# A change to a kernel

A Trainium2 kernel in Tile. Each change is traced through the code before it is run; then its result is given, and at the end why.

## The inputs

The reference program's inputs, by name, type and shape:

~~~text
L0_attn_hidden_states: float32 [8, 512, 128]
L0_attn_Wq: float32 [128, 128]
L0_attn_bq: float32 [128]
L0_attn_Wk: float32 [128, 128]
L0_attn_bk: float32 [128]
L0_attn_Wv: float32 [128, 128]
L0_attn_bv: float32 [128]
L0_attn_Wo: float32 [128, 128]
L0_attn_bo: float32 [128]
L0_attn_lambda_q1: float32 [16]
L0_attn_lambda_k1: float32 [16]
L0_attn_lambda_q2: float32 [16]
L0_attn_lambda_k2: float32 [16]
L0_attn_ln_w: float32 [128]
L0_attn_ln_b: float32 [128]
L0_ffn_W1: float32 [8, 128, 512]
L0_ffn_b1: float32 [8, 512]
L0_ffn_W2: float32 [8, 512, 128]
L0_ffn_b2: float32 [8, 128]
~~~

## The kernel

This version passes the check below.

~~~python
from collections import deque
from contextlib import ExitStack
import concourse.bass as bass
import concourse.tile as tile
from concourse import bass_utils, mybir
from concourse.masks import make_identity
from concourse._compat import with_exitstack
F32 = mybir.dt.float32
F16 = mybir.dt.float16
BF = mybir.dt.bfloat16
I32 = mybir.dt.int32
AF = mybir.ActivationFunctionType
ALU = mybir.AluOpType
AX = mybir.AxisListType
PSUM = bass.MemoryType.PSUM
P = 128
NB = 8
S = 512
D = 128
NH = 8
HD = 16
NJ = 4
NT = NB * NJ
E = 8
FF = 512
NFC = FF // P
EPS = 1e-5
LAMBDA_INIT = 0.8
NU = (NT * P + E * (P - 1)) // P
NUP = 40
XS = 256.0
WS = 256.0
HS = XS * WS
RW2 = FF
RB1 = RW2 + FF
RCC = RB1 + 2 * NFC
REC = RCC + D
@with_exitstack
def kernel_body(
    ctx: ExitStack,
    tc: tile.TileContext,
    x, Wq, bq, Wk, bk, Wv, bv, Wo, bo, lq1, lk1, lq2, lk2, ln_w, ln_b,
    W1, b1, W2, b2, out,
):
    nc = tc.nc
    scr_q = nc.dram_tensor("scr_q", [NB, 6, P, S], BF, kind="Internal").ap()
    scr_k = nc.dram_tensor("scr_k", [NB, 6, P, S], BF, kind="Internal").ap()
    scr_m = nc.dram_tensor("scr_m", [2 * NB, 2, 4 * NJ, P], BF, kind="Internal").ap()
    scr_s = nc.dram_tensor("scr_s", [NB, P, NJ, D], F32, kind="Internal").ap()
    scr_x = nc.dram_tensor("scr_x", [NT * P, D], F32, kind="Internal").ap()
    scr_y = nc.dram_tensor("scr_y", [NU * P, D], F32, kind="Internal").ap()
    scr_e = nc.dram_tensor("scr_e", [E + 1, P, REC], F32, kind="Internal").ap()
    cst = ctx.enter_context(tc.tile_pool(name="cst", bufs=1))
    res = ctx.enter_context(tc.tile_pool(name="res", bufs=1))
    wk2 = ctx.enter_context(tc.tile_pool(name="wk2", bufs=2))
    wk3 = ctx.enter_context(tc.tile_pool(name="wk3", bufs=3))
    epool = ctx.enter_context(tc.tile_pool(name="epool", bufs=8))
    wpool = ctx.enter_context(tc.tile_pool(name="wpool", bufs=3))
    p_sc = ctx.enter_context(tc.tile_pool(name="p_sc", bufs=2, space=PSUM))
    p_mx = ctx.enter_context(tc.tile_pool(name="p_mx", bufs=2, space=PSUM))
    p_av = ctx.enter_context(tc.tile_pool(name="p_av", bufs=1, space=PSUM))
    p_h = ctx.enter_context(tc.tile_pool(name="p_h", bufs=1, space=PSUM))
    p_m = ctx.enter_context(tc.tile_pool(name="p_m", bufs=2, space=PSUM))
    def mtile(name, shape=None, dt=F32):
        return p_m.tile(shape or [P, 512], dt, tag="m", name=name)
    def const(name, shape, dt=F32):
        return cst.tile(shape, dt, tag=name, name=name)
    xt = {}
    def load_x(b):
        xt[b] = wk3.tile([P, NJ, D], F32, tag="xin", name=f"xin{b}", bufs=4)
        nc.sync.dma_start(xt[b], x[b].rearrange("(p j) d -> p j d", j=NJ))
    load_x(0)
    wq_sb = const("wq_sb", [P, D])
    wk_sb = const("wk_sb", [P, D])
    wv_sb = const("wv_sb", [P, D])
    wo_sb = const("wo_sb", [P, D])
    nc.scalar.dma_start(wq_sb, Wq)
    nc.scalar.dma_start(wk_sb, Wk)
    qkb = const("qkb", [P, 2])
    nc.scalar.dma_start(qkb[:, 0:1], bq.rearrange("(p o) -> p o", o=1))
    nc.scalar.dma_start(qkb[:, 1:2], bk.rearrange("(p o) -> p o", o=1))
    lam_in = const("lam_in", [P, 4, HD])
    for i, l in enumerate((lq1, lk1, lq2, lk2)):
        nc.scalar.dma_start(lam_in[:, i, :], l.partition_broadcast(P))
    nc.scalar.dma_start(wv_sb, Wv)
    bv_bc = const("bv_bc", [P, D])
    nc.scalar.dma_start(bv_bc, bv.partition_broadcast(P))
    load_x(1)
    nc.sync.dma_start(wo_sb, Wo)
    lnwb = const("lnwb", [P, 2])
    nc.sync.dma_start(lnwb[:, 0:1], ln_w.rearrange("(p o) -> p o", o=1))
    nc.sync.dma_start(lnwb[:, 1:2], ln_b.rearrange("(p o) -> p o", o=1))
    bo_bc = const("bo_bc", [P, D])
    nc.sync.dma_start(bo_bc, bo.partition_broadcast(P))
    for b in range(2, 4):
        load_x(b)
    b1row = const("b1row", [E * NFC, P])
    nc.sync.dma_start(b1row, b1.rearrange("e (c p) -> (e c) p", p=P))
    ident = const("ident", [P, P])
    make_identity(nc, ident)
    ident16 = const("ident16", [P, P], BF)
    nc.vector.tensor_copy(ident16, ident)
    iota_i = const("iota_i", [P, P], I32)
    nc.gpsimd.iota(iota_i, pattern=[[1, P]], base=0, channel_multiplier=0)
    iota_f = const("iota_f", [P, P])
    nc.vector.tensor_copy(iota_f, iota_i)
    iota_b = const("iota_b", [P, P], BF)
    nc.vector.tensor_copy(iota_b, iota_i)
    pid_i = const("pid_i", [P, 1], I32)
    nc.gpsimd.iota(pid_i, pattern=[[0, 1]], base=0, channel_multiplier=1)
    pid_f = const("pid_f", [P, 1])
    nc.vector.tensor_copy(pid_f, pid_i)
    upper = const("upper", [P, P], BF)
    nc.vector.tensor_scalar(upper, iota_f, pid_f, None, op0=ALU.is_gt)
    ones16 = const("ones16", [P, P], BF)
    nc.vector.memset(ones16, 1.0)
    mhalf = const("mhalf", [P, NT])
    nc.gpsimd.memset(mhalf, -0.5)
    wqp = const("wqp", [P, HD, NH])
    wkp = const("wkp", [P, HD, NH])
    nc.vector.tensor_scalar(
        wqp, wq_sb.rearrange("p (h d) -> p d h", d=HD), 0.25, None, op0=ALU.mult
    )
    nc.vector.tensor_copy(wkp, wk_sb.rearrange("p (h d) -> p d h", d=HD))
    wqp = wqp.rearrange("p d h -> p (d h)")
    wkp = wkp.rearrange("p d h -> p (d h)")
    identp = const("identp", [P, HD, NH])
    nc.vector.tensor_copy(identp, ident.rearrange("p (h d) -> p d h", d=HD))
    pb = mtile("ps_b")
    nc.tensor.matmul(
        pb[:, :2], lhsT=identp.rearrange("p d h -> p (d h)"), rhs=qkb, start=True, stop=True
    )
    qkbp = const("qkbp", [P, 2])
    nc.vector.tensor_scalar(qkbp[:, 0:1], pb[:, 0:1], 0.25, None, op0=ALU.mult)
    nc.vector.tensor_copy(qkbp[:, 1:2], pb[:, 1:2])
    lprod = const("lprod", [P, 2, HD])
    for i in range(2):
        nc.vector.tensor_mul(lprod[:, i, :], lam_in[:, 2 * i, :], lam_in[:, 2 * i + 1, :])
    lsum = const("lsum", [P, 2])
    nc.vector.tensor_reduce(lsum, lprod, AX.X, ALU.add)
    lexp = const("lexp", [P, 2])
    nc.scalar.activation(lexp, lsum, AF.Exp)
    nlam = const("nlam", [P, 1])
    nc.vector.tensor_sub(nlam, lexp[:, 1:2], lexp[:, 0:1])
    nc.vector.tensor_scalar(nlam, nlam, LAMBDA_INIT, None, op0=ALU.subtract)
    wvm = const("wvm", [P, D // 2])
    nc.vector.scalar_tensor_tensor(
        wvm, wv_sb[:, D // 2:], nlam, wv_sb[:, :D // 2], op0=ALU.mult, op1=ALU.add
    )
    bvm = const("bvm", [P, D // 2])
    nc.vector.scalar_tensor_tensor(
        bvm, bv_bc[:, D // 2:], nlam, bv_bc[:, :D // 2], op0=ALU.mult, op1=ALU.add
    )
    NST = 3
    qst = [const(f"qst{i}", [P, NH, S], BF) for i in range(NST)]
    kst = [const(f"kst{i}", [P, NH, S], BF) for i in range(NST)]
    vag = [const(f"vag{i}", [P, NJ, 4, 32]) for i in range(NB)]
    def fixed(b):
        nc.gpsimd.memset(vag[b][:, :, :, 17:32], 0.0)
        nc.gpsimd.memset(vag[b][:, :, :, 16:17], 1.0)
    for t in kst:
        nc.vector.memset(t[96:98], 1.0)
    def rstd_of(mv, n, tag):
        ve = wk3.tile([P, n], F32, tag="ve" + tag, name="ve" + tag)
        nc.vector.tensor_scalar(ve, mv[:, :, 1], EPS, None, op0=ALU.add)
        r = wk3.tile([P, n], F32, tag="rs" + tag, name="rs" + tag)
        nc.gpsimd.tensor_tensor(r, ve, mhalf[:, :n], op=ALU.pow)
        return r
    def norm_tiles(src, dst, tag, first):
        st = wk3.tile([P, NJ, 6], F32, tag="st" + tag, name="st" + tag)
        mv = wk3.tile([P, NJ, 2], F32, tag="mv" + tag, name="mv" + tag)
        for j in range(NJ):
            nc.vector.bn_stats(st[:, j, :], src[:, j, :])
        for j in range(NJ):
            nc.vector.bn_aggr(mv[:, j, :], st[:, j, :])
        r = rstd_of(mv, NJ, tag)
        nm = wk3.tile([P, NJ], F32, tag="nm" + tag, name="nm" + tag)
        nc.vector.tensor_scalar(nm, mv[:, :, 0], -1.0, None, op0=ALU.mult)
        for j in range(NJ):
            eng = nc.vector if first else nc.gpsimd
            eng.tensor_scalar(
                dst[:, j, :], src[:, j, :], nm[:, j:j + 1], r[:, j:j + 1],
                op0=ALU.add, op1=ALU.mult,
            )
    s01 = const("s01", [P, NT])
    def layer_norm(b):
        if b + 3 < NB and b > 0:
            load_x(b + 3)
        xs = xt.pop(b)
        xn = epool.tile([P, NJ, D], F32, tag="e", name=f"xn{b}")
        norm_tiles(xs, xn, "x", b == 0)
        nc.vector.tensor_tensor(
            s01[:, b * NJ:(b + 1) * NJ], xn[:, :, 0], xn[:, :, 1], op=ALU.add
        )
        nc.sync.dma_start(
            scr_x[b * NJ * P:(b + 1) * NJ * P].rearrange("(j p) d -> p j d", p=P),
            xn,
        )
        return xn
    def prep(b, xn):
        tr = mtile(f"ps_t{b}")
        for j in range(NJ):
            nc.tensor.transpose(tr[:, j * P:(j + 1) * P], xn[:, j, :], ident)
        xT = wk2.tile([P, S], F32, tag="xT", name=f"xT{b}")
        nc.scalar.copy(xT, tr)
        yield
        for w, bi, scr in ((wqp, 0, scr_q), (wkp, 1, scr_k)):
            ps = mtile(f"ps_qk{b}_{bi}")
            nc.tensor.matmul(ps, lhsT=w, rhs=xT, start=True, stop=True)
            pl = wk2.tile([P, 3, S], BF, tag="pl", name=f"pl{b}_{bi}")
            r1 = wk2.tile([P, S], F32, tag="r1", name=f"r1{b}_{bi}")
            nc.scalar.activation(pl[:, 0, :], ps, AF.Identity, bias=qkbp[:, bi:bi + 1])
            nc.vector.scalar_tensor_tensor(
                r1, ps, qkbp[:, bi:bi + 1], pl[:, 0, :], op0=ALU.add, op1=ALU.subtract
            )
            nc.gpsimd.tensor_scalar(
                pl[:, 1, :], r1, 1.0, 0.0, op0=ALU.mult, op1=ALU.add
            )
            nc.gpsimd.tensor_tensor(pl[:, 2, :], r1, pl[:, 1, :], op=ALU.subtract)
            yield
            pick = (0, 0, 0, 1, 1, 2) if bi == 0 else (0, 1, 2, 0, 1, 0)
            sv = scr[b].rearrange("t p s -> p t s")
            if bi == 0:
                nc.sync.dma_start(sv[:, 0:3, :], pl[:, 0:1, :].to_broadcast([P, 3, S]))
                nc.sync.dma_start(sv[:, 3:5, :], pl[:, 1:2, :].to_broadcast([P, 2, S]))
                nc.sync.dma_start(sv[:, 5:6, :], pl[:, 2:3, :])
            else:
                nc.sync.dma_start(sv[:, 0:3, :], pl)
                nc.sync.dma_start(sv[:, 3:5, :], pl[:, 0:2, :])
                nc.sync.dma_start(sv[:, 5:6, :], pl[:, 0:1, :])
            yield
        pv = mtile(f"ps_v{b}")
        for j in range(NJ):
            nc.tensor.matmul(
                pv[:, j * 64:(j + 1) * 64], lhsT=xT[:, j * P:(j + 1) * P], rhs=wvm,
                start=True, stop=True,
            )
        nc.vector.tensor_tensor(
            vag[b][:, :, :, 0:HD],
            pv[:, :NJ * 64].rearrange("p (j h d) -> p j h d", j=NJ, d=HD),
            bvm.rearrange("p (h d) -> p h d", d=HD).unsqueeze(1).to_broadcast([P, NJ, 4, HD]),
            op=ALU.add,
        )
        fixed(b)
        yield
    def load_stacks(b):
        for dst, scr in ((qst, scr_q), (kst, scr_k)):
            nc.sync.dma_start(
                dst[b % NST][0:96].rearrange("p h s -> p (h s)"),
                scr[b].rearrange("t (d h) s -> (t d) (h s)", h=NH),
            )
    def rowmax(gm):
        b, g = gm // 2, gm % 2
        qs, ks = qst[b % NST], kst[b % NST]
        mx = wk2.tile([P, 4 * NJ], F32, tag="mx", name=f"mx{gm}")
        for h in range(4 * g, 4 * g + 4):
            for j in range(NJ):
                ps = p_mx.tile([P, S], F32, tag="mx", name=f"ps_mx{b}_{h}_{j}")
                nc.tensor.matmul(
                    ps, lhsT=qs[0:96, h, j * P:(j + 1) * P], rhs=ks[0:96, h, :],
                    start=True, stop=True,
                )
                i = (h % 4) * NJ + j
                nc.vector.tensor_reduce(mx[:, i:i + 1], ps, AX.X, ALU.max)
                if h % 4 == 3 and j == NJ - 1:
                    break
                yield
        nm = wk2.tile([P, 2, 4 * NJ], BF, tag="nmx", name=f"nmx{gm}")
        nc.vector.tensor_scalar(nm[:, 0, :], mx, -1.0, None, op0=ALU.mult)
        nc.vector.scalar_tensor_tensor(
            nm[:, 1, :], mx, -1.0, nm[:, 0, :], op0=ALU.mult, op1=ALU.subtract
        )
        tp = mtile(f"ps_nm{gm}", [P, P], BF)
        nc.tensor.transpose(tp[0:32, :], nm.rearrange("p r c -> p (r c)"), ident16)
        nt = wk2.tile([32, P], BF, tag="nt", name=f"nt{gm}")
        nc.vector.tensor_copy(nt, tp[0:32, :])
        nc.sync.dma_start(scr_m[gm].rearrange("r c p -> (r c) p"), nt)
        nc.sync.dma_start(
            qs[96:98, 4 * g:4 * g + 4, :].rearrange("p h s -> p (h s)"),
            scr_m[gm].rearrange("r c p -> r (c p)"),
        )
        yield
    aS = {}
    def attention(gm):
        b, g = gm // 2, gm % 2
        qs, ks, va = qst[b % NST], kst[b % NST], vag[b]
        if True:
            av = p_av.tile([P, S], F32, tag="av", name=f"ps_av{b}_{g}")
            for c in range(NJ):
                es = []
                for jh in range(4):
                    h = 4 * g + jh
                    ps = p_sc.tile([P, S], F32, tag="sc", name=f"ps_sc{b}_{h}_{c}")
                    nc.tensor.matmul(
                        ps, lhsT=ks[0:98, h, c * P:(c + 1) * P], rhs=qs[0:98, h, :],
                        start=True, stop=True,
                    )
                    e = epool.tile([P, S], F32, tag="e", name=f"e{b}_{h}_{c}")
                    nc.scalar.activation(e, ps, AF.Exp)
                    es.append(e)
                    yield
                for jh in range(4):
                    nc.tensor.matmul(
                        av[32 * jh:32 * jh + 32, :], lhsT=va[:, c, jh, :], rhs=es[jh],
                        start=(c == 0), stop=(c == NJ - 1), tile_position=(0, 32 * jh),
                    )
            avs = wk2.tile([P, S], F32, tag="avs", name=f"avs{b}_{g}")
            nc.scalar.copy(avs, av)
            fill.append(attn_out(b, g, avs))
    def attn_out(b, g, avs):
        tr = mtile(f"ps_a{b}_{g}")
        for j in range(NJ):
            nc.tensor.transpose(tr[:, j * P:(j + 1) * P], avs[:, j * P:(j + 1) * P], ident)
        tv = tr.rearrange("p (j h c) -> p j h c", j=NJ, c=32)
        rd = wk2.tile([P, NJ, 4], F32, tag="rd", name=f"rd{b}_{g}")
        nc.vector.reciprocal(rd, tv[:, :, :, HD])
        if g == 0:
            aS[b] = wk2.tile([P, NJ, D], F32, tag="aS", name=f"aS{b}")
        a = aS[b]
        nc.vector.tensor_tensor(
            a[:, :, g * 64:(g + 1) * 64].rearrange("p j (h d) -> p j h d", d=HD),
            tv[:, :, :, 0:HD], rd.unsqueeze(3).to_broadcast([P, NJ, 4, HD]), op=ALU.mult,
        )
        yield
        if g == 0:
            return
        an = wk2.tile([P, NJ, D], F32, tag="an", name=f"an{b}")
        norm_tiles(a, an, "a", False)
        yield
        tr = mtile(f"ps_at{b}")
        for j in range(NJ):
            nc.tensor.transpose(tr[:, j * P:(j + 1) * P], an[:, j, :], ident)
        aT = wk2.tile([P, S], F32, tag="aT", name=f"aT{b}")
        nc.scalar.copy(aT, tr)
        yield
        po = mtile(f"ps_o{b}")
        for j in range(NJ):
            nc.tensor.matmul(
                po[:, j * P:(j + 1) * P], lhsT=aT[:, j * P:(j + 1) * P], rhs=wop,
                start=True, stop=True,
            )
        s_sb = wk2.tile([P, NJ, D], F32, tag="an", name=f"s{b}")
        nc.vector.tensor_tensor(
            s_sb, po.rearrange("p (j d) -> p j d", d=D),
            bop.unsqueeze(1).to_broadcast([P, NJ, D]), op=ALU.add,
        )
        nc.sync.dma_start(scr_s[b], s_sb)
        yield
    osc = 0.5 * (1.0 - LAMBDA_INIT)
    wop = const("wop", [P, D])
    bop = const("bop", [P, D])
    def out_proj_setup():
        nc.vector.tensor_scalar(
            wop, wo_sb, lnwb[:, 0:1], osc, op0=ALU.mult, op1=ALU.mult
        )
        lb = const("lb", [P, P])
        nc.vector.tensor_scalar(
            lb, lnwb[:, 1:2].to_broadcast([P, P]), osc, None, op0=ALU.mult
        )
        ps = mtile("ps_bo")
        nc.tensor.matmul(ps[:, :D], lhsT=lb, rhs=wo_sb, start=True, stop=True)
        nc.vector.scalar_tensor_tensor(
            bop, bo_bc, 0.5, ps[:, :D], op0=ALU.mult, op1=ALU.add
        )
    nb1 = const("nb1", [P, E, NFC])
    def expert_setup():
        ps = mtile("ps_b1")
        nc.tensor.transpose(ps[:, :E * NFC], b1row, ident[:E * NFC, :E * NFC])
        nc.vector.tensor_scalar(
            nb1.rearrange("p e c -> p (e c)"), ps[:, :E * NFC], -HS, None, op0=ALU.mult
        )
        yield
        for e in range(E):
            w1 = wk2.tile([P, FF], F32, tag="f", name=f"w1in{e}")
            w2 = wk2.tile([P, NFC, D], F32, tag="th", name=f"w2in{e}")
            b2e = wk2.tile([P, 2, D], F32, tag="b2e", name=f"b2e{e}")
            nc.sync.dma_start(w1, W1[e])
            nc.sync.dma_start(w2, W2[e].rearrange("(c p) d -> p c d", p=P))
            nc.sync.dma_start(b2e[:, 0, :], b2[e].partition_broadcast(P))
            nc.sync.dma_start(b2e[:, 1, :], b2[(e + 1) % E].partition_broadcast(P))
            rec = wpool.tile([P, REC], F32, tag="w", name=f"rec{e}")
            hl = rec[:, :RW2].bitcast(F16)
            hi, lo = hl[:, 0:FF], hl[:, FF:2 * FF]
            w2s = rec[:, RW2:RB1]
            nc.scalar.activation(hi, w1, AF.Copy, scale=WS)
            nc.vector.scalar_tensor_tensor(
                lo, w1, WS, hi, op0=ALU.mult, op1=ALU.subtract
            )
            nc.gpsimd.tensor_scalar(
                w2s, w2.rearrange("p c d -> p (c d)"), 0.5 / HS, 0.0,
                op0=ALU.mult, op1=ALU.add,
            )
            nc.vector.tensor_copy(rec[:, RB1:RB1 + NFC], nb1[:, e, :])
            nc.vector.tensor_scalar(
                rec[:, RB1 + NFC:RCC], nb1[:, e, :], -1.0, None, op0=ALU.mult
            )
            nb = wk2.tile([P, NFC, P], F32, tag="aS", name=f"nb{e}")
            nc.scalar.copy(nb, nb1[:, e, :].unsqueeze(2).to_broadcast([P, NFC, P]))
            ps = mtile(f"ps_c{e}")
            for c in range(NFC):
                nc.tensor.matmul(
                    ps[:, :D], lhsT=nb[:, c, :],
                    rhs=w2s[:, c * D:(c + 1) * D],
                    start=(c == 0), stop=(c == NFC - 1),
                )
            nc.vector.tensor_tensor(
                b2e[:, 0, :], b2e[:, 0, :], b2e[:, 1, :], op=ALU.add
            )
            nc.vector.scalar_tensor_tensor(
                rec[:, RCC:], b2e[:, 0, :], 0.5, ps[:, :D], op0=ALU.mult, op1=ALU.subtract
            )
            nc.sync.dma_start(scr_e[e], rec)
            if e == 0:
                nc.sync.dma_start(scr_e[E], rec)
            yield
    inv_i = const("inv_i", [P, NUP], I32)
    pos_i = const("pos_i", [P, NT], I32)
    grp_i = const("grp_i", [P, NUP], I32)
    def floor_nonneg(src, n, tag):
        ti = const("fi" + tag, [P, n], I32)
        nc.vector.tensor_copy(ti, src)
        tf = const("ff" + tag, [P, n])
        nc.vector.tensor_copy(tf, ti)
        gt = const("fg" + tag, [P, n])
        nc.vector.tensor_tensor(gt, tf, src, op=ALU.is_gt)
        nc.vector.tensor_sub(tf, tf, gt)
        return tf
    def routing():
        sg = const("sg", [P, NT])
        nc.vector.tensor_scalar(sg, s01, 0.0, None, op0=ALU.is_ge)
        nc.vector.tensor_scalar(sg, sg, 2.0, -1.0, op0=ALU.mult, op1=ALU.add)
        ab = const("ab", [P, NT])
        nc.vector.tensor_mul(ab, s01, sg)
        fl = floor_nonneg(ab, NT, "s")
        nc.vector.tensor_mul(fl, fl, sg)
        nc.vector.tensor_scalar(fl, fl, 32.0, None, op0=ALU.add)
        h8 = const("h8", [P, NT])
        nc.vector.tensor_scalar(h8, fl, 0.125, None, op0=ALU.mult)
        f8 = floor_nonneg(h8, NT, "h")
        hm = const("hm", [P, NT])
        nc.vector.scalar_tensor_tensor(hm, f8, -8.0, fl, op0=ALU.mult, op1=ALU.add)
        oh = const("oh", [P, E, NT])
        oh16 = const("oh16", [P, E, NT], BF)
        for g in range(E):
            nc.vector.tensor_scalar(oh[:, g, :], hm, float(g), None, op0=ALU.is_equal)
        nc.vector.tensor_copy(oh16, oh)
        yield
        rank = mtile("ps_rank")
        tot = mtile("ps_tot")
        ohf = oh16.rearrange("p g t -> p (g t)")
        nc.tensor.matmul(rank[:, :E * NT], lhsT=upper, rhs=ohf, start=True, stop=True)
        nc.tensor.matmul(tot[:, :E * NT], lhsT=ones16, rhs=ohf, start=True, stop=True)
        tots = const("tots", [P, E, NT])
        nc.vector.tensor_copy(tots.rearrange("p g t -> p (g t)"), tot[:, :E * NT])
        keep = const("keep", [P, E, NT])
        nc.vector.memset(keep, 1.0)
        nc.vector.memset(keep[:, :, 0:1], 0.0)
        cum = const("cum", [P, E, NT])
        nc.vector.tensor_tensor_scan(
            cum.rearrange("p g t -> p (g t)"), keep.rearrange("p g t -> p (g t)"),
            tots.rearrange("p g t -> p (g t)"), 0.0, op0=ALU.mult, op1=ALU.add,
        )
        tl = const("tl", [P, E])
        nc.vector.tensor_scalar(
            tl, cum[:, :, NT - 1], float(P - 1), 1.0 / P, op0=ALU.add, op1=ALU.mult
        )
        nt = floor_nonneg(tl, E, "t")
        end = const("end", [P, E])
        nc.vector.tensor_tensor_scan(
            end, keep[:, 0, 1:2].to_broadcast([P, E]), nt, 0.0, op0=ALU.mult, op1=ALU.add
        )
        beg = const("beg", [P, E])
        nc.vector.tensor_sub(beg, end, nt)
        nc.vector.tensor_scalar(beg, beg, float(P), None, op0=ALU.mult)
        at = const("at", [P, E, NT])
        nc.vector.tensor_sub(at, cum, tots)
        nc.vector.tensor_tensor(
            at, at, rank[:, :E * NT].rearrange("p (g t) -> p g t", t=NT), op=ALU.add
        )
        nc.vector.tensor_tensor(
            at, at, beg.unsqueeze(2).to_broadcast([P, E, NT]), op=ALU.add
        )
        nc.vector.tensor_mul(at, at, oh)
        pos = const("pos", [P, NT])
        nc.vector.tensor_reduce(pos, at.rearrange("p g t -> p t g"), AX.X, ALU.add)
        nc.vector.tensor_copy(pos_i, pos)
        pu = const("pu", [P, NT])
        nc.vector.tensor_scalar(pu, pos, 1.0 / P, None, op0=ALU.mult)
        pu = floor_nonneg(pu, NT, "u")
        pr = const("pr", [P, NT])
        nc.vector.scalar_tensor_tensor(
            pr, pu, -float(P), pos, op0=ALU.mult, op1=ALU.add
        )
        ge = const("ge", [P, NUP, E])
        nc.vector.tensor_tensor(
            ge, iota_f[:, :NUP].unsqueeze(2).to_broadcast([P, NUP, E]),
            end.unsqueeze(1).to_broadcast([P, NUP, E]), op=ALU.is_ge,
        )
        gs = const("gs", [P, NUP])
        nc.vector.tensor_reduce(gs, ge, AX.X, ALU.add)
        nc.vector.tensor_scalar(gs, gs, float(E - 1), None, op0=ALU.min)
        nc.vector.tensor_copy(grp_i, gs)
        yield
        ps = mtile("ps_inv")
        beq = wk2.tile([P, NT, NUP], BF, tag="r1", name="beq")
        nc.vector.tensor_tensor(
            beq, iota_b[:, :NUP].unsqueeze(1).to_broadcast([P, NT, NUP]),
            pu.unsqueeze(2).to_broadcast([P, NT, NUP]), op=ALU.is_equal,
        )
        bb = wk2.tile([P, NT, 2, NUP], BF, tag="pl2", name="bb", bufs=1)
        nc.vector.tensor_tensor(
            bb[:, :, 0, :], beq, iota_b[:, :NT].unsqueeze(2).to_broadcast([P, NT, NUP]),
            op=ALU.mult,
        )
        nc.vector.tensor_scalar(bb[:, :, 1, :], beq, pid_f, None, op0=ALU.mult)
        yield
        for t in range(NT):
            A = wk3.tile([P, P], BF, tag="A", name=f"A{t}")
            nc.vector.tensor_scalar(A, iota_b, pr[:, t:t + 1], None, op0=ALU.is_equal)
            nc.tensor.matmul(
                ps[:, :2 * NUP], lhsT=A, rhs=bb[:, t].rearrange("p r u -> p (r u)"),
                start=(t == 0), stop=(t == NT - 1),
            )
            if t % 8 == 7:
                yield
        iv = const("iv", [P, 2, NUP])
        nc.vector.tensor_copy(iv.rearrange("p r u -> p (r u)"), ps[:, :2 * NUP])
        ivf = const("ivf", [P, NUP])
        nc.vector.scalar_tensor_tensor(
            ivf, iv[:, 0, :], float(P), iv[:, 1, :], op0=ALU.mult, op1=ALU.add
        )
        nc.vector.tensor_copy(inv_i, ivf)
        yield
    slots = {}
    def slot_load(u):
        xg = wk3.tile([P, D], F32, tag="xg", name=f"xg{u}", bufs=4)
        nc.gpsimd.indirect_dma_start(
            out=xg, out_offset=None, in_=scr_x,
            in_offset=bass.IndirectOffsetOnAxis(ap=inv_i[:, u:u + 1], axis=0),
        )
        w = wpool.tile([P, 2, REC], F32, tag="w", name=f"w{u}")
        r = nc.sync.value_load(grp_i[0:1, u:u + 1], min_val=0, max_val=E - 1)
        nc.sync.dma_start(
            w, scr_e[bass.ds(r, 2)].rearrange("e p f -> p e f")
        )
        slots[u] = (xg, w)
    def slot(u):
        if u == 0:
            slot_load(0)
            slot_load(1)
        if u + 2 < NU:
            slot_load(u + 2)
        xg, w = slots.pop(u)
        tr = mtile(f"ps_x{u}")
        nc.tensor.transpose(tr[:, :P], xg, ident)
        xf = wk2.tile([P, P], F32, tag="xf", name=f"xf{u}")
        nc.scalar.activation(xf, tr[:, :P], AF.Copy, scale=XS)
        xh = wk2.tile([P, 2, P], F16, tag="xh", name=f"xh{u}")
        nc.gpsimd.tensor_scalar(xh[:, 0, :], xf, 1.0, 0.0, op0=ALU.mult, op1=ALU.add)
        nc.gpsimd.tensor_tensor(xh[:, 1, :], xf, xh[:, 0, :], op=ALU.subtract)
        yield
        hid = []
        w1 = w[:, :, :RW2].bitcast(F16)
        for e in range(2):
            ph = p_h.tile([P, FF], F32, tag="h", name=f"ps_h{u}_{e}")
            for c in range(NFC):
                for n, (wi, xi) in enumerate(((0, 0), (0, 1), (1, 0))):
                    nc.tensor.matmul(
                        ph[:, c * P:(c + 1) * P],
                        lhsT=w1[:, e, wi * FF + c * P:wi * FF + (c + 1) * P],
                        rhs=xh[:, xi, :], start=(n == 0), stop=(n == 2),
                    )
                if c == 1:
                    yield
            hd = wk2.tile([P, NFC, P], F32, tag="hd", name=f"hd{u}_{e}", bufs=3)
            if e == 0:
                nbs = w[:, 0, RB1:RB1 + NFC]
                nc.vector.tensor_tensor(
                    hd, ph.rearrange("p (c t) -> p c t", t=P),
                    nbs.unsqueeze(2).to_broadcast([P, NFC, P]), op=ALU.max,
                )
            else:
                for c in range(NFC):
                    nc.scalar.activation(
                        hd[:, c, :], ph[:, c * P:(c + 1) * P], AF.Relu,
                        bias=w[:, 1, RB1 + NFC + c:RB1 + NFC + c + 1],
                    )
            hid.append(hd)
            yield
        py = mtile(f"ps_y{u}")
        for e in range(2):
            w2s = w[:, e, RW2:RB1]
            for c in range(NFC):
                nc.tensor.matmul(
                    py[:, :D], lhsT=hid[e][:, c, :], rhs=w2s[:, c * D:(c + 1) * D],
                    start=(e == 0 and c == 0), stop=(e == 1 and c == NFC - 1),
                )
                if c == 1:
                    yield
            if e == 0:
                yield
        ys = wk3.tile([P, D], F32, tag="ys", name=f"ys{u}")
        nc.scalar.copy(ys, py[:, :D])
        nc.gpsimd.tensor_tensor(ys, ys, w[:, 0, RCC:], op=ALU.add)
        nc.sync.dma_start(scr_y[u * P:(u + 1) * P], ys)
        yield
    def finish(b):
        f = wk2.tile([P, NJ, D], F32, tag="f", name=f"f{b}")
        for j in range(NJ):
            t = b * NJ + j
            nc.gpsimd.indirect_dma_start(
                out=f[:, j, :], out_offset=None, in_=scr_y,
                in_offset=bass.IndirectOffsetOnAxis(ap=pos_i[:, t:t + 1], axis=0),
            )
        xs = wk3.tile([P, NJ, D], F32, tag="xin", name=f"xo{b}", bufs=4)
        nc.sync.dma_start(xs, x[b].rearrange("(p j) d -> p j d", j=NJ))
        sb = wk2.tile([P, NJ, D], F32, tag="aS", name=f"sb{b}")
        nc.sync.dma_start(sb, scr_s[b])
        th = wk2.tile([P, NJ, D], F32, tag="th", name=f"th{b}")
        nc.scalar.activation(th, f, AF.Tanh, scale=0.5)
        nc.vector.scalar_tensor_tensor(th, th, 1.0, f, op0=ALU.add, op1=ALU.mult)
        yield
        nc.gpsimd.tensor_tensor(th, th, sb, op=ALU.mult)
        nc.vector.tensor_tensor(xs, th, xs, op=ALU.add)
        nc.sync.dma_start(out[b].rearrange("(p j) d -> p j d", j=NJ), xs)
        yield
    fill = deque()
    back = deque()
    def take(q):
        while q:
            try:
                next(q[0])
                return True
            except StopIteration:
                q.popleft()
        return False
    def drain(gen):
        for _ in gen:
            pass
    drain(prep(0, layer_norm(0)))
    load_stacks(0)
    xns = {b: layer_norm(b) for b in range(1, NB)}
    drain(rowmax(0))
    for b in range(1, NB):
        drain(prep(b, xns[b]))
        if b < 2:
            load_stacks(b)
    out_proj_setup()
    drain(routing())
    drain(rowmax(1))
    drain(expert_setup())
    for u in range(NU):
        back.append(slot(u))
    per = 16
    total = 2 * NB * per
    n_back = NU * 9
    done = 0
    for gm in range(2 * NB):
        if gm % 2 == 0 and gm // 2 + 2 < NB:
            load_stacks(gm // 2 + 2)
        mxg = rowmax(gm + 2) if gm + 2 < 2 * NB else iter(())
        step = 0
        for _ in attention(gm):
            next(mxg, None)
            take(fill)
            step += 1
            want = (gm * per + step) * n_back // (total - 32)
            while done < want and take(back):
                done += 1
        drain(mxg)
    while take(back):
        pass
    while take(fill):
        pass
    fin = [finish(b) for b in range(NB)]
    for f in fin:
        drain(f)
_INS = ['L0_attn_hidden_states', 'L0_attn_Wq', 'L0_attn_bq', 'L0_attn_Wk', 'L0_attn_bk',
        'L0_attn_Wv', 'L0_attn_bv', 'L0_attn_Wo', 'L0_attn_bo', 'L0_attn_lambda_q1',
        'L0_attn_lambda_k1', 'L0_attn_lambda_q2', 'L0_attn_lambda_k2', 'L0_attn_ln_w',
        'L0_attn_ln_b', 'L0_ffn_W1', 'L0_ffn_b1', 'L0_ffn_W2', 'L0_ffn_b2']
_OUTS = [((8, 512, 128), 'float32')]
def kernel(**inputs):
    import numpy as _np
    import concourse.bacc as _bacc
    import concourse.tile as _tile
    from concourse import mybir as _mybir
    from concourse.bass_utils import run_bass_kernel_spmd as _run
    nc = _bacc.Bacc("TRN2", target_bir_lowering=False, num_devices=1)
    arrays, args = {}, []
    for name in _INS:
        a = _np.ascontiguousarray(inputs[name])
        if a.dtype.kind in "iu":
            a = a.astype(_np.int64)
        arrays[f"in_{name}_dram"] = a
        args.append(nc.dram_tensor(f"in_{name}_dram", a.shape, _mybir.dt.from_np(a.dtype), kind="ExternalInput").ap())
    for i, (shape, dtype) in enumerate(_OUTS):
        dt = _mybir.dt.from_np(_np.dtype(dtype))
        args.append(nc.dram_tensor(f"out_{i}_dram", shape, dt, kind="ExternalOutput").ap())
    with _tile.TileContext(nc, schedule_with_timeline_sim=True) as tc:
        kernel_body(tc, *args)
    r = _run(nc, [arrays], core_ids=[0])
    got = tuple(r.results[0][f"out_{i}_dram"] for i in range(len(_OUTS)))
    return got[0]
~~~

## The check

Each version is built for the chip and then run in the instruction-level simulator with its race detector on. The run must end, and the outputs must be finite and agree with the reference within bounds. A version can fail by a data race, a semaphore race, a deadlock, NaN or inf, wrong values, a read of memory that it has not written, or a refusal by the build. The simulator fills memory that was never written with NaN and refuses most reads of bytes that still belong to an earlier tile. Tile gives a tile its slot at its first write; tiles of one tag take their slots in the order in which the code first writes them, while other ready work may be reordered; a deadlock over slots is found when the kernel is built. The race detector takes semaphore waits and drains, with what follows from them, as order. Queue order serves between TensorE's matmuls and transposes, except in the row-tile case below; on another engine it does not order a compute instruction's write after an earlier compute instruction's read, whatever the distance. It also counts as data races, when nothing orders them, two engines on one PSUM bank and 32-partition quadrant, reads included; two matmuls from different row tiles of one tiling mode into one bank and quadrant; and two Pool instructions in which different Q7 cores both read or both write the same 16 partitions, the cores being counted from each operand's start partition. A wait on an engine's compute instruction covers its earlier compute instructions. Most reads of SBUF or PSUM bytes last written under another tensor's name are refused, padding included.

## Change 1, to the kernel above

~~~diff
--- before.py
+++ after.py
@@ -1,5 +1,5 @@
 from collections import deque
-from contextlib import ExitStack
+from contextlib import ExitStack, nullcontext
 import concourse.bass as bass
 import concourse.tile as tile
 from concourse import bass_utils, mybir
@@ -31,10 +31,9 @@
 XS = 256.0
 WS = 256.0
 HS = XS * WS
-RW2 = FF
-RB1 = RW2 + FF
-RCC = RB1 + 2 * NFC
-REC = RCC + D
+RB1 = FF
+RB2 = RB1 + NFC
+REC = RB2 + D
 @with_exitstack
 def kernel_body(
     ctx: ExitStack,
@@ -43,8 +42,8 @@
     W1, b1, W2, b2, out,
 ):
     nc = tc.nc
-    scr_q = nc.dram_tensor("scr_q", [NB, 6, P, S], BF, kind="Internal").ap()
-    scr_k = nc.dram_tensor("scr_k", [NB, 6, P, S], BF, kind="Internal").ap()
+    scr_q = nc.dram_tensor("scr_q", [NB, 3, P, S], BF, kind="Internal").ap()
+    scr_k = nc.dram_tensor("scr_k", [NB, 3, P, S], BF, kind="Internal").ap()
     scr_m = nc.dram_tensor("scr_m", [2 * NB, 2, 4 * NJ, P], BF, kind="Internal").ap()
     scr_s = nc.dram_tensor("scr_s", [NB, P, NJ, D], F32, kind="Internal").ap()
     scr_x = nc.dram_tensor("scr_x", [NT * P, D], F32, kind="Internal").ap()
@@ -67,35 +66,37 @@
         return cst.tile(shape, dt, tag=name, name=name)
     xt = {}
     def load_x(b):
-        xt[b] = wk3.tile([P, NJ, D], F32, tag="xin", name=f"xin{b}", bufs=4)
+        if b % 2 == 0:
+            xt["t"] = wpool.tile([P, 2, NJ, D], F32, tag="w", name=f"xin{b}", bufs=4)
+        xt[b] = xt["t"][:, b % 2]
         nc.sync.dma_start(xt[b], x[b].rearrange("(p j) d -> p j d", j=NJ))
     load_x(0)
     wq_sb = const("wq_sb", [P, D])
     wk_sb = const("wk_sb", [P, D])
     wv_sb = const("wv_sb", [P, D])
     wo_sb = const("wo_sb", [P, D])
+    qkb = const("qkb", [P, 2])
+    bv_bc = const("bv_bc", [P, D])
+    lam_in = const("lam_in", [P, 4, HD])
+    lnwb = const("lnwb", [P, 2])
+    bo_bc = const("bo_bc", [P, D])
+    b1row = const("b1row", [E * NFC, P])
     nc.scalar.dma_start(wq_sb, Wq)
     nc.scalar.dma_start(wk_sb, Wk)
-    qkb = const("qkb", [P, 2])
-    nc.scalar.dma_start(qkb[:, 0:1], bq.rearrange("(p o) -> p o", o=1))
+    nc.sync.dma_start(qkb[:, 0:1], bq.rearrange("(p o) -> p o", o=1))
     nc.scalar.dma_start(qkb[:, 1:2], bk.rearrange("(p o) -> p o", o=1))
-    lam_in = const("lam_in", [P, 4, HD])
+    for b in range(1, NB):
+        load_x(b)
+    nc.scalar.dma_start(wv_sb, Wv)
     for i, l in enumerate((lq1, lk1, lq2, lk2)):
         nc.scalar.dma_start(lam_in[:, i, :], l.partition_broadcast(P))
-    nc.scalar.dma_start(wv_sb, Wv)
-    bv_bc = const("bv_bc", [P, D])
     nc.scalar.dma_start(bv_bc, bv.partition_broadcast(P))
-    load_x(1)
-    nc.sync.dma_start(wo_sb, Wo)
-    lnwb = const("lnwb", [P, 2])
-    nc.sync.dma_start(lnwb[:, 0:1], ln_w.rearrange("(p o) -> p o", o=1))
-    nc.sync.dma_start(lnwb[:, 1:2], ln_b.rearrange("(p o) -> p o", o=1))
-    bo_bc = const("bo_bc", [P, D])
-    nc.sync.dma_start(bo_bc, bo.partition_broadcast(P))
-    for b in range(2, 4):
-        load_x(b)
-    b1row = const("b1row", [E * NFC, P])
     nc.sync.dma_start(b1row, b1.rearrange("e (c p) -> (e c) p", p=P))
+    def late_loads():
+        nc.sync.dma_start(wo_sb, Wo)
+        nc.sync.dma_start(lnwb[:, 0:1], ln_w.rearrange("(p o) -> p o", o=1))
+        nc.sync.dma_start(lnwb[:, 1:2], ln_b.rearrange("(p o) -> p o", o=1))
+        nc.sync.dma_start(bo_bc, bo.partition_broadcast(P))
     ident = const("ident", [P, P])
     make_identity(nc, ident)
     ident16 = const("ident16", [P, P], BF)
@@ -158,15 +159,14 @@
     def fixed(b):
         nc.gpsimd.memset(vag[b][:, :, :, 17:32], 0.0)
         nc.gpsimd.memset(vag[b][:, :, :, 16:17], 1.0)
-    for t in kst:
-        nc.vector.memset(t[96:98], 1.0)
+    nc.gpsimd.memset(kst[0][96:98], 1.0)
     def rstd_of(mv, n, tag):
         ve = wk3.tile([P, n], F32, tag="ve" + tag, name="ve" + tag)
         nc.vector.tensor_scalar(ve, mv[:, :, 1], EPS, None, op0=ALU.add)
         r = wk3.tile([P, n], F32, tag="rs" + tag, name="rs" + tag)
         nc.gpsimd.tensor_tensor(r, ve, mhalf[:, :n], op=ALU.pow)
         return r
-    def norm_tiles(src, dst, tag, first):
+    def norm_tiles(src, dst, tag, eng=None, act=False):
         st = wk3.tile([P, NJ, 6], F32, tag="st" + tag, name="st" + tag)
         mv = wk3.tile([P, NJ, 2], F32, tag="mv" + tag, name="mv" + tag)
         for j in range(NJ):
@@ -175,20 +175,28 @@
             nc.vector.bn_aggr(mv[:, j, :], st[:, j, :])
         r = rstd_of(mv, NJ, tag)
         nm = wk3.tile([P, NJ], F32, tag="nm" + tag, name="nm" + tag)
-        nc.vector.tensor_scalar(nm, mv[:, :, 0], -1.0, None, op0=ALU.mult)
-        for j in range(NJ):
-            eng = nc.vector if first else nc.gpsimd
-            eng.tensor_scalar(
-                dst[:, j, :], src[:, j, :], nm[:, j:j + 1], r[:, j:j + 1],
-                op0=ALU.add, op1=ALU.mult,
-            )
+        if act:
+            nc.vector.scalar_tensor_tensor(
+                nm, mv[:, :, 0], -1.0, r, op0=ALU.mult, op1=ALU.mult
+            )
+        else:
+            nc.vector.tensor_scalar(nm, mv[:, :, 0], -1.0, None, op0=ALU.mult)
+        for j in range(NJ):
+            if act:
+                nc.scalar.activation(
+                    dst[:, j, :], src[:, j, :], AF.Identity,
+                    bias=nm[:, j:j + 1], scale=r[:, j:j + 1],
+                )
+            else:
+                eng.tensor_scalar(
+                    dst[:, j, :], src[:, j, :], nm[:, j:j + 1], r[:, j:j + 1],
+                    op0=ALU.add, op1=ALU.mult,
+                )
     s01 = const("s01", [P, NT])
     def layer_norm(b):
-        if b + 3 < NB and b > 0:
-            load_x(b + 3)
         xs = xt.pop(b)
         xn = epool.tile([P, NJ, D], F32, tag="e", name=f"xn{b}")
-        norm_tiles(xs, xn, "x", b == 0)
+        norm_tiles(xs, xn, "x", eng=nc.vector if b == 0 else None, act=b > 0)
         nc.vector.tensor_tensor(
             s01[:, b * NJ:(b + 1) * NJ], xn[:, :, 0], xn[:, :, 1], op=ALU.add
         )
@@ -197,7 +205,12 @@
             xn,
         )
         return xn
-    def prep(b, xn):
+    def prep(b, xn=None):
+        if xn is None:
+            xn = wk2.tile([P, NJ, D], F32, tag="xp", name=f"xp{b}")
+            nc.sync.dma_start(
+                xn, scr_x[b * NJ * P:(b + 1) * NJ * P].rearrange("(j p) d -> p j d", p=P)
+            )
         tr = mtile(f"ps_t{b}")
         for j in range(NJ):
             nc.tensor.transpose(tr[:, j * P:(j + 1) * P], xn[:, j, :], ident)
@@ -209,25 +222,21 @@
             nc.tensor.matmul(ps, lhsT=w, rhs=xT, start=True, stop=True)
             pl = wk2.tile([P, 3, S], BF, tag="pl", name=f"pl{b}_{bi}")
             r1 = wk2.tile([P, S], F32, tag="r1", name=f"r1{b}_{bi}")
-            nc.scalar.activation(pl[:, 0, :], ps, AF.Identity, bias=qkbp[:, bi:bi + 1])
+            h0 = 2 * bi
+            nc.scalar.activation(pl[:, h0, :], ps, AF.Identity, bias=qkbp[:, bi:bi + 1])
             nc.vector.scalar_tensor_tensor(
-                r1, ps, qkbp[:, bi:bi + 1], pl[:, 0, :], op0=ALU.add, op1=ALU.subtract
-            )
-            nc.gpsimd.tensor_scalar(
-                pl[:, 1, :], r1, 1.0, 0.0, op0=ALU.mult, op1=ALU.add
-            )
-            nc.gpsimd.tensor_tensor(pl[:, 2, :], r1, pl[:, 1, :], op=ALU.subtract)
-            yield
-            pick = (0, 0, 0, 1, 1, 2) if bi == 0 else (0, 1, 2, 0, 1, 0)
-            sv = scr[b].rearrange("t p s -> p t s")
-            if bi == 0:
-                nc.sync.dma_start(sv[:, 0:3, :], pl[:, 0:1, :].to_broadcast([P, 3, S]))
-                nc.sync.dma_start(sv[:, 3:5, :], pl[:, 1:2, :].to_broadcast([P, 2, S]))
-                nc.sync.dma_start(sv[:, 5:6, :], pl[:, 2:3, :])
+                r1, ps, qkbp[:, bi:bi + 1], pl[:, h0, :], op0=ALU.add, op1=ALU.subtract
+            )
+            pi = (0, 1, 2) if bi == 0 else (2, 1, 0)
+            if b == 0:
+                nc.vector.tensor_copy(pl[:, 1, :], r1)
+                nc.vector.tensor_tensor(pl[:, pi[2], :], r1, pl[:, 1, :], op=ALU.subtract)
             else:
-                nc.sync.dma_start(sv[:, 0:3, :], pl)
-                nc.sync.dma_start(sv[:, 3:5, :], pl[:, 0:2, :])
-                nc.sync.dma_start(sv[:, 5:6, :], pl[:, 0:1, :])
+                nc.gpsimd.tensor_scalar(
+                    pl[:, 1, :], r1, 1.0, 0.0, op0=ALU.mult, op1=ALU.add
+                )
+                nc.gpsimd.tensor_tensor(pl[:, pi[2], :], r1, pl[:, 1, :], op=ALU.subtract)
+            nc.sync.dma_start(scr[b].rearrange("t p s -> p t s"), pl)
             yield
         pv = mtile(f"ps_v{b}")
         for j in range(NJ):
@@ -243,12 +252,14 @@
         )
         fixed(b)
         yield
-    def load_stacks(b):
-        for dst, scr in ((qst, scr_q), (kst, scr_k)):
-            nc.sync.dma_start(
-                dst[b % NST][0:96].rearrange("p h s -> p (h s)"),
-                scr[b].rearrange("t (d h) s -> (t d) (h s)", h=NH),
-            )
+    def load_stacks(b, h0=0, h1=NH):
+        for dst, scr, lows in ((qst, scr_q, (0, 0, 0)), (kst, scr_k, (0, 1, 2))):
+            sv = scr[b].rearrange("t (d h) s -> (t d) h s", h=NH)
+            for row, n, lo in ((0, 48, lows[0]), (48, 32, lows[1]), (80, 16, lows[2])):
+                nc.sync.dma_start(
+                    dst[b % NST][row:row + n, h0:h1, :],
+                    sv[16 * lo:16 * lo + n, h0:h1, :],
+                )
     def rowmax(gm):
         b, g = gm // 2, gm % 2
         qs, ks = qst[b % NST], kst[b % NST]
@@ -325,7 +336,7 @@
         if g == 0:
             return
         an = wk2.tile([P, NJ, D], F32, tag="an", name=f"an{b}")
-        norm_tiles(a, an, "a", False)
+        norm_tiles(a, an, "a", eng=nc.gpsimd)
         yield
         tr = mtile(f"ps_at{b}")
         for j in range(NJ):
@@ -362,52 +373,32 @@
         nc.vector.scalar_tensor_tensor(
             bop, bo_bc, 0.5, ps[:, :D], op0=ALU.mult, op1=ALU.add
         )
-    nb1 = const("nb1", [P, E, NFC])
     def expert_setup():
+        b1s = const("b1s", [P, E, NFC])
         ps = mtile("ps_b1")
         nc.tensor.transpose(ps[:, :E * NFC], b1row, ident[:E * NFC, :E * NFC])
         nc.vector.tensor_scalar(
-            nb1.rearrange("p e c -> p (e c)"), ps[:, :E * NFC], -HS, None, op0=ALU.mult
-        )
-        yield
+            b1s.rearrange("p e c -> p (e c)"), ps[:, :E * NFC], HS, None, op0=ALU.mult
+        )
         for e in range(E):
             w1 = wk2.tile([P, FF], F32, tag="f", name=f"w1in{e}")
-            w2 = wk2.tile([P, NFC, D], F32, tag="th", name=f"w2in{e}")
             b2e = wk2.tile([P, 2, D], F32, tag="b2e", name=f"b2e{e}")
             nc.sync.dma_start(w1, W1[e])
-            nc.sync.dma_start(w2, W2[e].rearrange("(c p) d -> p c d", p=P))
             nc.sync.dma_start(b2e[:, 0, :], b2[e].partition_broadcast(P))
             nc.sync.dma_start(b2e[:, 1, :], b2[(e + 1) % E].partition_broadcast(P))
-            rec = wpool.tile([P, REC], F32, tag="w", name=f"rec{e}")
-            hl = rec[:, :RW2].bitcast(F16)
+            rec = wk2.tile([P, REC], F32, tag="rec", name=f"rec{e}")
+            hl = rec[:, :RB1].bitcast(F16)
             hi, lo = hl[:, 0:FF], hl[:, FF:2 * FF]
-            w2s = rec[:, RW2:RB1]
             nc.scalar.activation(hi, w1, AF.Copy, scale=WS)
             nc.vector.scalar_tensor_tensor(
                 lo, w1, WS, hi, op0=ALU.mult, op1=ALU.subtract
             )
+            nc.vector.tensor_copy(rec[:, RB1:RB2], b1s[:, e, :])
+            nc.gpsimd.tensor_tensor(
+                b2e[:, 0, :], b2e[:, 0, :], b2e[:, 1, :], op=ALU.add
+            )
             nc.gpsimd.tensor_scalar(
-                w2s, w2.rearrange("p c d -> p (c d)"), 0.5 / HS, 0.0,
-                op0=ALU.mult, op1=ALU.add,
-            )
-            nc.vector.tensor_copy(rec[:, RB1:RB1 + NFC], nb1[:, e, :])
-            nc.vector.tensor_scalar(
-                rec[:, RB1 + NFC:RCC], nb1[:, e, :], -1.0, None, op0=ALU.mult
-            )
-            nb = wk2.tile([P, NFC, P], F32, tag="aS", name=f"nb{e}")
-            nc.scalar.copy(nb, nb1[:, e, :].unsqueeze(2).to_broadcast([P, NFC, P]))
-            ps = mtile(f"ps_c{e}")
-            for c in range(NFC):
-                nc.tensor.matmul(
-                    ps[:, :D], lhsT=nb[:, c, :],
-                    rhs=w2s[:, c * D:(c + 1) * D],
-                    start=(c == 0), stop=(c == NFC - 1),
-                )
-            nc.vector.tensor_tensor(
-                b2e[:, 0, :], b2e[:, 0, :], b2e[:, 1, :], op=ALU.add
-            )
-            nc.vector.scalar_tensor_tensor(
-                rec[:, RCC:], b2e[:, 0, :], 0.5, ps[:, :D], op0=ALU.mult, op1=ALU.subtract
+                rec[:, RB2:], b2e[:, 0, :], 0.5, 0.0, op0=ALU.mult, op1=ALU.add
             )
             nc.sync.dma_start(scr_e[e], rec)
             if e == 0:
@@ -415,7 +406,7 @@
             yield
     inv_i = const("inv_i", [P, NUP], I32)
     pos_i = const("pos_i", [P, NT], I32)
-    grp_i = const("grp_i", [P, NUP], I32)
+    grp_i = const("grp_i", [P, 2, NUP], I32)
     def floor_nonneg(src, n, tag):
         ti = const("fi" + tag, [P, n], I32)
         nc.vector.tensor_copy(ti, src)
@@ -499,7 +490,13 @@
         gs = const("gs", [P, NUP])
         nc.vector.tensor_reduce(gs, ge, AX.X, ALU.add)
         nc.vector.tensor_scalar(gs, gs, float(E - 1), None, op0=ALU.min)
-        nc.vector.tensor_copy(grp_i, gs)
+        nc.vector.tensor_copy(grp_i[:, 0, :], gs)
+        g2 = const("g2", [P, NUP])
+        nc.vector.tensor_scalar(
+            g2, gs, float(E - 1), -float(E), op0=ALU.is_equal, op1=ALU.mult
+        )
+        nc.vector.scalar_tensor_tensor(g2, gs, 1.0, g2, op0=ALU.add, op1=ALU.add)
+        nc.vector.tensor_copy(grp_i[:, 1, :], g2)
         yield
         ps = mtile("ps_inv")
         beq = wk2.tile([P, NT, NUP], BF, tag="r1", name="beq")
@@ -538,11 +535,19 @@
             out=xg, out_offset=None, in_=scr_x,
             in_offset=bass.IndirectOffsetOnAxis(ap=inv_i[:, u:u + 1], axis=0),
         )
-        w = wpool.tile([P, 2, REC], F32, tag="w", name=f"w{u}")
-        r = nc.sync.value_load(grp_i[0:1, u:u + 1], min_val=0, max_val=E - 1)
-        nc.sync.dma_start(
-            w, scr_e[bass.ds(r, 2)].rearrange("e p f -> p e f")
-        )
+        w = wpool.tile([P, 2, REC + FF], F32, tag="w", name=f"w{u}", bufs=4)
+        with tc.issue_after(slots["dma"]) if "dma" in slots else nullcontext():
+            r = nc.sync.value_load(grp_i[0:1, 0, u:u + 1], min_val=0, max_val=E - 1)
+            r2 = nc.sync.value_load(grp_i[0:1, 1, u:u + 1], min_val=0, max_val=E - 1)
+            nc.sync.dma_start(
+                w[:, :, :REC], scr_e[bass.ds(r, 2)].rearrange("e p f -> p e f")
+            )
+            for e, ri in enumerate((r, r2)):
+                dma = nc.sync.dma_start(
+                    w[:, e, REC:].rearrange("p (o c d) -> p o c d", o=1, d=D),
+                    W2[bass.ds(ri, 1)].rearrange("e (c p) d -> p e c d", p=P),
+                )
+        slots["dma"] = dma.ins
         slots[u] = (xg, w)
     def slot(u):
         if u == 0:
@@ -560,7 +565,7 @@
         nc.gpsimd.tensor_tensor(xh[:, 1, :], xf, xh[:, 0, :], op=ALU.subtract)
         yield
         hid = []
-        w1 = w[:, :, :RW2].bitcast(F16)
+        w1 = w[:, :, :RB1].bitcast(F16)
         for e in range(2):
             ph = p_h.tile([P, FF], F32, tag="h", name=f"ps_h{u}_{e}")
             for c in range(NFC):
@@ -574,22 +579,22 @@
                     yield
             hd = wk2.tile([P, NFC, P], F32, tag="hd", name=f"hd{u}_{e}", bufs=3)
             if e == 0:
-                nbs = w[:, 0, RB1:RB1 + NFC]
-                nc.vector.tensor_tensor(
-                    hd, ph.rearrange("p (c t) -> p c t", t=P),
-                    nbs.unsqueeze(2).to_broadcast([P, NFC, P]), op=ALU.max,
-                )
+                for c in range(NFC):
+                    nc.vector.tensor_scalar(
+                        hd[:, c, :], ph[:, c * P:(c + 1) * P],
+                        w[:, 0, RB1 + c:RB1 + c + 1], 0.0, op0=ALU.add, op1=ALU.max,
+                    )
             else:
                 for c in range(NFC):
                     nc.scalar.activation(
                         hd[:, c, :], ph[:, c * P:(c + 1) * P], AF.Relu,
-                        bias=w[:, 1, RB1 + NFC + c:RB1 + NFC + c + 1],
+                        bias=w[:, 1, RB1 + c:RB1 + c + 1],
                     )
             hid.append(hd)
             yield
         py = mtile(f"ps_y{u}")
         for e in range(2):
-            w2s = w[:, e, RW2:RB1]
+            w2s = w[:, e, REC:]
             for c in range(NFC):
                 nc.tensor.matmul(
                     py[:, :D], lhsT=hid[e][:, c, :], rhs=w2s[:, c * D:(c + 1) * D],
@@ -600,8 +605,8 @@
             if e == 0:
                 yield
         ys = wk3.tile([P, D], F32, tag="ys", name=f"ys{u}")
-        nc.scalar.copy(ys, py[:, :D])
-        nc.gpsimd.tensor_tensor(ys, ys, w[:, 0, RCC:], op=ALU.add)
+        nc.scalar.activation(ys, py[:, :D], AF.Copy, scale=0.5 / HS)
+        nc.gpsimd.tensor_tensor(ys, ys, w[:, 0, RB2:REC], op=ALU.add)
         nc.sync.dma_start(scr_y[u * P:(u + 1) * P], ys)
         yield
     def finish(b):
@@ -612,7 +617,7 @@
                 out=f[:, j, :], out_offset=None, in_=scr_y,
                 in_offset=bass.IndirectOffsetOnAxis(ap=pos_i[:, t:t + 1], axis=0),
             )
-        xs = wk3.tile([P, NJ, D], F32, tag="xin", name=f"xo{b}", bufs=4)
+        xs = wk2.tile([P, NJ, D], F32, tag="xo", name=f"xo{b}")
         nc.sync.dma_start(xs, x[b].rearrange("(p j) d -> p j d", j=NJ))
         sb = wk2.tile([P, NJ, D], F32, tag="aS", name=f"sb{b}")
         nc.sync.dma_start(sb, scr_s[b])
@@ -637,44 +642,51 @@
     def drain(gen):
         for _ in gen:
             pass
-    drain(prep(0, layer_norm(0)))
-    load_stacks(0)
-    xns = {b: layer_norm(b) for b in range(1, NB)}
+    xns = {0: layer_norm(0)}
+    drain(prep(0, xns[0]))
+    load_stacks(0, 0, 4)
+    load_stacks(0, 4, 8)
+    for b in range(1, NB):
+        xns[b] = layer_norm(b)
     drain(rowmax(0))
-    for b in range(1, NB):
-        drain(prep(b, xns[b]))
-        if b < 2:
-            load_stacks(b)
+    drain(routing())
+    drain(expert_setup())
+    drain(prep(1, xns[1]))
+    load_stacks(1)
+    for i in (1, 2):
+        nc.gpsimd.memset(kst[i][96:98], 1.0)
+    drain(rowmax(1))
+    late_loads()
     out_proj_setup()
-    drain(routing())
-    drain(rowmax(1))
-    drain(expert_setup())
     for u in range(NU):
         back.append(slot(u))
     per = 16
+    last = 4
     total = 2 * NB * per
     n_back = NU * 9
     done = 0
     for gm in range(2 * NB):
         if gm % 2 == 0 and gm // 2 + 2 < NB:
+            drain(prep(gm // 2 + 2))
             load_stacks(gm // 2 + 2)
+        if gm == 2 * NB - last + 1:
+            while take(back):
+                pass
+            for b in range(NB - 1):
+                fill.append(finish(b))
         mxg = rowmax(gm + 2) if gm + 2 < 2 * NB else iter(())
         step = 0
         for _ in attention(gm):
             next(mxg, None)
             take(fill)
             step += 1
-            want = (gm * per + step) * n_back // (total - 32)
+            want = (gm * per + step) * n_back // (total - last * per)
             while done < want and take(back):
                 done += 1
         drain(mxg)
-    while take(back):
-        pass
     while take(fill):
         pass
-    fin = [finish(b) for b in range(NB)]
-    for f in fin:
-        drain(f)
+    drain(finish(NB - 1))
 _INS = ['L0_attn_hidden_states', 'L0_attn_Wq', 'L0_attn_bq', 'L0_attn_Wk', 'L0_attn_bk',
         'L0_attn_Wv', 'L0_attn_bv', 'L0_attn_Wo', 'L0_attn_bo', 'L0_attn_lambda_q1',
         'L0_attn_lambda_k1', 'L0_attn_lambda_q2', 'L0_attn_lambda_k2', 'L0_attn_ln_w',
~~~

### Trace

1. The hunks, in order.
- Imports: `nullcontext`.
- Constants: `RB1 = 512`, `RB2 = 516`, `REC = 644` (was 1160).
- `scr_q`, `scr_k`: three planes instead of six.
- `load_x`: pairs of batches in `wpool` tag "w", `bufs=4`; all eight loads issued early.
- `late_loads`: wo, lnwb and bo moved.
- `kst` ones: Pool memsets, `kst[0]` early, 1 and 2 later.
- `norm_tiles`: ScalarE path.
- `prep`: may reload xn from `scr_x` into new wk2 tag "xp"; k planes stored in reverse.
- `load_stacks`: three row blocks per tensor.
- `expert_setup`: record without W2, new wk2 tag "rec".
- `grp_i`: two rows, new const `g2`.
- `slot_load`: w is `[P, 2, REC + FF]`, W2 loaded directly, `issue_after`.
- `slot`: bias then max, 0.5/HS applied at the end.
- `finish`: new wk2 tag "xo".
- Driver: reordered; `finish(0..6)` queued at `gm == 13`.

2. Stacks. For q the planes are high, mid, low (0, 1, 2). For k, `h0 = 2` puts high in plane 2, and `pi[2] = 0` puts low in plane 0. Rows 0:48 pair q0·k0, q1·k1, q2·k2: high·low, mid·mid, low·high. Rows 48:80 take q planes 0,1 and k planes 1,2: high·mid, mid·high. Rows 80:96 take q plane 0 and k plane 2: high·high. These are the six products of the old `pick`. The largest source index is 32 + 16 = 48, inside 3·16 rows. This closes.

3. Ones rows. Attention reads `ks[0:98]`. `kst[0]` is set before `attention(0)`; the loop over `(1, 2)` precedes `attention(2)` and `attention(4)`. Later loads write rows 0 to 95 only, so the ones survive. `rowmax` reads 0:96. Closed.

4. Normalisation on ScalarE: nm = -mean·r, then r·x + nm, which equals (x - mean)·r. Scale and bias are [P, 1] operands, which the Trainium skill (ScalarE: Activation LUTs) allows. Batch 0 passes `eng=nc.vector`, and the attention path passes Pool with SBUF operands. Closed.

5. Expert numbers. h = ph + HS·b1, clipped at 0, times W2, times 0.5/HS, plus 0.5·(b2[e] + b2[e+1]). The old form took max(ph, -HS·b1) for e == 0 and corrected through `ps_c`; the sums agree. `g2` is gs + 1, minus 8 where gs = 7, so 0 for that case, matching `scr_e[E]` holding record 0. Reads of w stay in 0:644 and 644:1156, both written by DMAs. Closed.

6. `issue_after`. On the first call "dma" is absent and `nullcontext()` is used. Afterwards each load on SP follows the previous W2 load. Slots of w go in order u = 0, 1, 2, ..., and `slot_load(u + 2)` needs the release of w(u - 2), whose users are traced earlier. No cycle follows from this edge. The four xin pairs use the four slots before w0, and their readers are traced earlier. Closed.

7. Space. Three wk2 tags and a larger wpool were added, so is the sum near the limit? Bytes per partition, rounded up to 32.
- cst: weights through b1row 3904; ident to mhalf 2752, giving 6656; wqp, wkp, identp 1536, giving 8192; qkbp through bvm 768, giving 8960; qst and kst 2·24576, giving 58112; vag 16384, giving 74496; s01, wop, bop, lb, b1s, giving 76288; inv_i 160, pos_i 128, grp_i 320, giving 76896; routing constants 9952 (oh, tots, keep, cum, at 1024 each, oh16 512, ge 1280, the rest 3040). cst = 86848.
- wk2, two buffers: xT 2048, pl 3072, r1 2560 (beq is 32·40·2), mx 64, nmx 64, nt 256, avs 2048, rd 64, aS 2048, an 2048, aT 2048, f 2048, b2e 1024, rec 2592, xp 2048, xf 512, xh 512, th 2048, xo 2048 = 29152, doubled 58304. hd 3·2048 = 6144, pl2 5120. wk2 = 69568.
- wk3: statistics 448·3 = 1344, A 768, xg 2048, ys 1536 = 5696.
- epool: 8·2048 = 16384.
- wpool: 2·1156·4 = 9248, times 4 = 36992.
Total: 86848 + 69568 + 5696 + 16384 + 36992 = 215488.

8. The limit. The Trainium skill (SBUF — State Buffer) gives 224 KiB active less 16 KiB for DMA descriptors, about 208 KiB = 212992 bytes. The total is 2496 bytes over. As a check, the same sum for the passing code is cst 86528, wk2 56192, wk3 13888 (xin 8192), epool 16384, wpool 3·9280 = 27840, in all 200832, which fits with 12160 to spare. The change adds 14656. All pools are entered on `ctx` and stay open to the end, so no bytes are shared between them.

9. The driver tail. At `gm == 13` fill holds `attn_out(6, 0)`, then `finish(0)` to `finish(6)` are appended. `attention(13)` yields 16 times with one `take(fill)` each. Take 1 runs `attn_out(6, 0)`; takes 2 and 3 run `finish(0)`; `finish(6)` runs at takes 14 and 15. `nc.sync.dma_start(scr_s[b], s_sb)` for b = 6 stands in `attn_out(6, 1)`, appended only after the sixteenth yield. Does anything else write `scr_s[6]`? Nothing does, so `nc.sync.dma_start(sb, scr_s[b])` for b = 6 is traced before its only writer and reads unwritten DRAM, NaN in the simulator. That is a second fault, at run time.

10. `finish(0..6)` reading `scr_y` is sound: `while take(back)` completes every slot first. `prep(2..7)` reads `scr_x`, written by `layer_norm` earlier in the trace. PSUM tags are unchanged at 2+2+1+1+2 = 8 banks.

11. Weighing. The arithmetic and stack layout hold. Two faults stand: SBUF need of 215488 bytes against about 212992, met while the kernel is built, and the early read of `scr_s[6]`, met only if the build goes through. The space refusal comes first. The remaining doubt is the exact limit, since the margin is 2496 bytes; were it to fit, the NaN from `scr_s[6]` would fail the run.

Verdict before the run: the build refuses it (chance of passing: 3 in 100).

### Result

The version was refused by the build.

~~~text
ValueError: Not enough space for pool "wpool" with 36.125 kb per partition, max_allocated=0 in MemoryType.SB. There was 33.53125 kb per partition left
  Pool allocated at kernel.py:57
  line 713, in kernel: kernel_body(tc, *args)
~~~

## Trying a fix

Steps 7 and 8 found the overflow: "wpool" asks 36.125 kb (36992 bytes) and 33.53125 kb is left, 2656 bytes short, 160 more than their 2496. Reusing tag "xp" for `xo` frees 4096. Step 9's early read of `scr_s[6]` is mended too, by queueing at `gm == 14`.

~~~diff
--- before.py
+++ after.py
@@ -618,5 +618,5 @@
                 in_offset=bass.IndirectOffsetOnAxis(ap=pos_i[:, t:t + 1], axis=0),
             )
-        xs = wk2.tile([P, NJ, D], F32, tag="xo", name=f"xo{b}")
+        xs = wk2.tile([P, NJ, D], F32, tag="xp", name=f"xo{b}")
         nc.sync.dma_start(xs, x[b].rearrange("(p j) d -> p j d", j=NJ))
         sb = wk2.tile([P, NJ, D], F32, tag="aS", name=f"sb{b}")
@@ -670,5 +670,5 @@
             drain(prep(gm // 2 + 2))
             load_stacks(gm // 2 + 2)
-        if gm == 2 * NB - last + 1:
+        if gm == 2 * NB - 2:
             while take(back):
                 pass
~~~

About 37.53 kb is left for 36.125. The last `xp` tile is consumed at `gm == 10`, before any `xo`, so no slot cycle arises. At `gm == 14` the queue holds `attn_out(6, 1)` ahead of `finish(0)`, so `scr_s[6]` is written first and `aS6` is no longer held across the `sb` tiles. The remaining risk is an unseen fault in the two register loads, the dynamic W2 DMA or `issue_after`, none of which has been run. Chance of passing: 82 in 100.

The patched version passed the check.

The run confirms that the pools fit with `xo` on tag "xp" and that the results agree with the reference; the patched version was not run on a chip. The patch cures the fault. The second hunk was never tested alone, so the run does not prove it was needed. It also moves `finish(0)` to `finish(5)` in the trace from `attention(13)` to `attention(14)`. Queueing only `finish(6)` later would leave the others where the change put them.

## Why change 1 failed

The deciding rule is the message's: a pool must fit in what the earlier pools leave. All pools are entered on `ctx`, so none gives its bytes back before `wpool` is placed. The kernel before the change was protected by its free space, which was smaller than the 14656 bytes that the change adds.

The second fault has its own rule: a DRAM read must be traced after the write that it needs, because order is only kept towards earlier accesses. Before the change every `finish` was created after `fill` had been emptied, which kept this.

On a chip. The build refuses this version, so no program exists and nothing reaches a chip.

The trace in hindsight. The forecast before the run was right. Steps 7 and 8 decided it, and the 36992 bytes for `wpool` match the message exactly. Step 8 is false in "2496 bytes over": the message gives 2656. The itemised sum recounts as written, so the 160 bytes lie in the assumed limit of 212992 or in an allocation not visible in the code; "12160 to spare" rests on the same limit. The doubt about the exact limit is settled: the version does not fit.

Step 9's second fault, `finish(6)` traced before `attn_out(6, 1)` writes `scr_s[6]`, is real by the code, but no run showed it. The patched version does not have it: at `gm == 14` `attn_out(6, 1)` already stands in `fill` ahead of every `finish`.

To carry over. When a change adds tags, enlarges tiles or raises buffer counts in a kernel near the SBUF limit, add up every open pool with its buffer counts, and treat a limit taken from a size table as approximate.
